# A change to a kernel

A Trainium2 kernel in raw Bass. Each change is traced through the code before it is run; then its result is given, and at the end why.

## The inputs

From the reference program:

~~~python
kernel_name = 'mk_gnn_ffn_d1_gnn_r32_8a2679'
~~~

The reference program's inputs, by name, type and shape:

~~~text
x: float32 [3125, 256]
src: int32 [53125]
dst: int32 [53125]
L0_gnn_W: float32 [256, 256]
L0_ffn_router_w: float32 [8, 256]
L0_ffn_w1: float32 [8, 256, 256]
L0_ffn_b1: float32 [8, 256]
L0_ffn_w2: float32 [8, 256, 256]
L0_ffn_b2: float32 [8, 256]
~~~

## The kernel

This version passes the check below. Parts that the changes do not touch are left out, as marked.

~~~python
import concourse.bass as bass
from concourse import mybir
from contextlib import ExitStack
F32 = mybir.dt.float32
F16 = mybir.dt.float16
BF16 = mybir.dt.bfloat16
I32 = mybir.dt.int32
U32 = mybir.dt.uint32
ALU = mybir.AluOpType
ACT = mybir.ActivationFunctionType
AXX = mybir.AxisListType.X
P = 128
def gnn_moe(nc, x, src, dst, W, router_w, w1, b1, w2, b2, out):
    N, D = x.shape
    E = src.shape[0]
    NE = router_w.shape[0]
    KD = D // P
    NT = -(-N // P)
    NP = NT * P
# ... lines 20 to 22 left out
    GPT = P // GROUP
    NG = NT * GPT
    J = 3
    WIN = J * P
    COLS = GROUP * NT
    BT = 5
    NB = NT // BT
    HG = NG // 2
    EC = 104
    EQ = 4
    NCH = EC * EQ
    EP = NCH * P
    TAB = EP + 4 * P
    PADNODE = NP
    PADVAL = float(PADNODE * NP + PADNODE)
# ... lines 38 to 44 stand in the diff
        def sb(name, shape, dt):
            return ctx.enter_context(nc.sbuf_tensor(name, shape, dt))
        def sem(name):
            return ctx.enter_context(nc.semaphore(name))
        X = sb("X", [P, NT, D], F32)
        identf = sb("identf", [P, P], F32)
        identh = sb("identh", [P, P], F16)
        WT = sb("WT", [P, KD, D], F32)
        rs = sb("rs", [P, NT], F32)
        rs2 = sb("rs2", [P, NT], F32)
# ... lines 55 to 60 stand in the diff
        wpow = sb("wpow", [1, 2], I32)
        deg = sb("deg", [P, NT], F32)
# ... lines 63 to 68 left out
        xT = sb("xT", [P, 5, KD, P], F32)
        Wsb = xT[:, 0:KD, :, :].rearrange("p h k n -> p h (k n)")
        rw = xT[0:NE, KD, :, :].rearrange("p k n -> p (k n)")
        b1s = xT[0:NE, KD + 1, :, :].rearrange("p k n -> p (k n)")
        ARENA = 57600
        arena = sb("arena", [P, ARENA], F16)
        lowhot = arena[:, 0:P * NCH].rearrange("p (j c) -> p j c", c=NCH)
        AT = arena[:, 0:2 * NT * BT * P].rearrange("p (s a k c) -> p s a k c", s=2, a=NT, k=BT)
        o = 2 * NT * BT * P
        H = arena[:, o:o + 2 * NT * D].rearrange("p (s t d) -> p s t d", s=2, t=NT)
# ... lines 79 to 92 stand in the diff
        def lay(base, first, end):
            at = [first]
            def piece(rows, shape, dt):
                n = 1
                for d in shape:
                    n *= d
                size = n * (2 if dt == F16 else 4)
                v = base[0:rows, at[0] // 2:(at[0] + size) // 2]
                at[0] += size
                assert at[0] <= end
                v = v if dt == F16 else v.bitcast(dt)
                if len(shape) == 2:
                    v = v.rearrange("p (a b) -> p a b", b=shape[1])
                if len(shape) == 3:
                    v = v.rearrange("p (a b c) -> p a b c", b=shape[1], c=shape[2])
                return v
            return piece
# ... lines 110 to 120 left out
        highh = early(P, [NCH], F16)
        highhot = early(P, [NT, NCH], F16)
        cmpb = early(P, [NCH], F32)
# ... lines 124 to 131 stand in the diff
        lowwI = late(P, [J, NG], I32)
        keywI = late(P, [J, NG], I32)
        lowk = late(P, [J, NG], F32)
        key = late(P, [J, NG], F32)
        tail = lay(arena, 2 * P * NCH, 2 * ARENA)
        rowm = tail(1, [NCH], F32)
        rowp = tail(1, [NCH], F32)
        grow = tail(P, [2, P], F32)
# ... lines 140 to 146 stand in the diff
        comb = moe(P, [NT, NE], F32)
        top = moe(P, [NT, 8], F32)
        topf = moe(P, [NT, 2], F32)
# ... lines 150 to 158 stand in the diff
        chmax = sb("chmax", [EC, EQ], F32)
        thrg = sb("thrg", [P, 2], F32)
# ... lines 161 to 168 left out
        kwin = sb("kwin", [1, MAXR], F32)
        roundsI = sb("roundsI", [1, 1], I32)
        gbase = sb("gbase", [P, J, NG], F32)
# ... lines 172 to 178 stand in the diff
        iota8 = sb("iota8", [P, NT, NE], F32)
        lt3 = sb("lt3", [P, NT], F32)
        done = sb("done", [1, 1], F32)
        bank = [ctx.enter_context(nc.psum_tensor(f"bank{i}", [P, 512], F32)) for i in range(8)]
# ... lines 183 to 189 left out
        s_v = sem("vector_chain")
# ... lines 191 to 194 left out
        s_mb = sem("prefix_maxima_spread")
# ... lines 196 to 199 left out
        s_rounds = sem("rounds_ready")
# ... lines 201 to 209 left out
        s_xn = sem("normalised_rows_ready")
        s_tr = sem("row_transposes_in_psum")
        s_xT = sem("row_transposes_copied")
# ... lines 213 to 219 left out
        s_wb = sem("feature_range_scale_spread")
# ... lines 221 to 226 left out
        s_cnt = sem("counts_in_psum")
# ... lines 228 to 232 left out
        s_aa = sem("aggregates_added")
        s_b1e = sem("pair_biases_ready")
        s_window = sem("window_starts_seen")
        s_lg1 = sem("tile_logits_in_psum")
        s_round_end = sem("round_done")
# ... lines 238 to 244 stand in the diff
        s_exd = sem("exponentials_ready")
        s_comb = sem("combine_ready")
        s_cT = sem("combine_transposes_in_psum")
# ... lines 248 to 254 stand in the diff
        s_yd = sem("expert_outputs_added")
        s_out = sem("outputs_written")
        block = ctx.enter_context(nc.Block())
        HR = 5
        CB = 2
        TB = 2
        AR = 5
        TPR = NT * BT
        AGR = NB * NT
        AB = NT // BT
        assert AB == BT == 5 and GPT == 8
        FREE_Y = 2 * BT
        HALFC = BT * P // 2
# ... lines 268 to 273 stand in the diff
        def row_slot(q):
            return bank[q][:, 0:D]
        def feat_slot(q):
            return bank[q][:, D:2 * D]
        def feature_loop(eng, rows, features):
            AHEAD = 2
            for q in range(AHEAD):
                rows(0, q)
            with eng.Fori(0, NT // 5 - 1) as i:
                for q in range(5):
                    n = q + AHEAD
                    rows(i + n // 5 if n >= 5 else i, n % 5)
                    features(i, q)
            for q in range(5):
                if q + AHEAD < 5:
                    rows(NT // 5 - 1, q + AHEAD)
                features(NT // 5 - 1, q)
# ... lines 291 to 300 left out
        def _(sp):
# ... lines 302 to 311 left out
            sp.dma_start(rw, router_w).then_inc(s_w, 16)
            sp.dma_start(b1s, b1).then_inc(s_w, 16)
# ... lines 314 to 317 left out
            sp.dma_start(X[0:cut, FULL, :], x[FULL * P:FULL * P + cut, :]).then_inc(s_x, 16)
            sp.dma_start(X[cut:TAIL, FULL, :], x[FULL * P + cut:N, :]).then_inc(s_x, 16)
            sp.wait_ge(s_val, 1)
            sp.wait_ge(s_const, 1)
# ... lines 322 to 339 stand in the diff
                             X[:, t:t + 6, :]).then_inc(s_out, 16)
            sp.wait_ge(s_yd, AR + NE * NT)
            sp.dma_start(out[FULL * P:FULL * P + cut, :], X[0:cut, FULL, :]).then_inc(s_out, 16)
            sp.dma_start(out[FULL * P + cut:N, :], X[cut:TAIL, FULL, :]).then_inc(s_out, 16)
            sp.wait_ge(s_out, 16 * (FULL // 6 + 2))
        @block.gpsimd
        def _(pool):
            pool.memset(edst[96:EC, :], PADNODE).then_inc(s_pad, 1)
            pool.wait_ge(s_pad, 1)
            pool.memset(esrc[96:EC, :], PADNODE).then_inc(s_pad, 1)
            pool.wait_ge(s_pad, 2)
            pool.memset(X[:, FULL, :], 0.0).then_inc(s_pad, 1)
            pool.sem_inc(s_hadd, HR)
            pool.sem_inc(s_aa, AR)
            pool.sem_inc(s_x2, HR)
            n = [0]
            def const(ins):
                n[0] += 1
                ins.then_inc(s_const, 1)
            def iota(tile, pattern, mult):
                const(pool.iota(tile, pattern=pattern, base=0, channel_multiplier=mult,
                                allow_small_or_imprecise_dtypes=True))
            const(pool.memset(padrow[:], PADVAL))
            const(pool.memset(identf[:], 0.0))
            pool.wait_ge(s_const, n[0])
# ... lines 365 to 370 stand in the diff
            iota(kwin[:], [[WIN, MAXR]], 0)
            iota(keytabf[:], [[1, NT], [NT, GROUP]], 0)
            iota(gbase[:], [[0, J], [COLS, NG]], 0)
# ... lines 374 to 391 left out
            with pool.Fori(0, NT // 5) as i:
                for q in range(5):
                    t = i * 5 + q
                    pool.wait_ge(s_hself, t + 1 + HR)
                    xt = X[:, bass.ds(t, 1), :].rearrange("p o d -> p (o d)")
                    pool.tensor_tensor(xt, xt, hself[:, q, :], ALU.add).then_inc(s_hadd, 1)
            R = pool.value_load(roundsI[0:1, 0:1], min_val=1, max_val=MAXR)
            with pool.Fori(0, R) as r:
# ... lines 400 to 403 left out
                with pool.Fori(0, NB) as b:
                    with pool.Fori(0, BT) as k:
                        for q in range(BT):
                            pool.wait_ge(s_ac, r * AGR + b * NT + k * BT + (q + AR + 1))
                            xt = X[:, bass.ds(k * BT + q, 1), :].rearrange("p o d -> p (o d)")
                            pool.tensor_tensor(xt, xt, aggs[:, q, :], ALU.add).then_inc(s_aa, 1)
            pool.wait_ge(s_wg, R * 32 + 32)
            pool.sem_inc(s_window, 1)
            pool.memset(done[:], 0.0).then_inc(s_round_end, 1)
# ... lines 413 to 420 stand in the diff
        def _(act):
            act.sem_inc(s_cc, CB)
            act.sem_inc(s_tc, TB)
# ... lines 424 to 429 stand in the diff
            act.activation(b1T[:], bank[6][:, 64:64 + KD * NE].rearrange("p (k n) -> p k n", k=KD),
                           ACT.Copy).then_inc(s_wTc, 1)
# ... lines 432 to 434 left out
            act.activation(deg[:], bank[7][:, 0:NT], ACT.Sqrt, bias=1.0).then_inc(s_sqrt, 1)
            def copy_rows(i, q):
                act.wait_ge(s_tr, i * 5 + (q + 1 + HR))
                act.activation(xT[:, q, :, :], row_slot(q).rearrange("p (k n) -> p k n", k=KD),
                               ACT.Copy).then_inc(s_xT, 1)
            def copy_features(i, q):
# ... lines 441 to 447 left out
                act.activation(hself[:, q, :], feat_slot(q), ACT.Copy, scale=rs2[:, bass.ds(t, 1)]).then_inc(s_hself, 1)
            act.wait_ge(s_rs, 1)
            feature_loop(act, copy_rows, copy_features)
            def step(r, k, bb, slot, ab, aslot):
                def aggregate(q):
                    n = r * AGR + ab * NT + k * BT + (q + 1)
                    act.wait_ge(s_rs, 1)
                    act.wait_ge(s_ag, n)
                    act.wait_ge(s_aa, n)
                    act.activation(aggs[:, q, :], half_slot(q), ACT.Copy,
                                   scale=rsdown[:, bass.ds(k * BT + q, 1)]).then_inc(s_ac, 1)
                if bb is None:
                    for q in range(BT):
                        aggregate(q)
                    return
                for g in range(GPT):
                    n = r * NG + bb * (BT * GPT) + k * GPT + (g + 1)
                    act.wait_ge(s_cnt, n + RING)
                    act.activation(CNT[:, :, g * GROUP:(g + 1) * GROUP],
                                   bank[g % CB][:, 0:COLS].rearrange("p (a d) -> p a d", a=NT),
                                   ACT.Copy).then_inc(s_cc, 1)
                    if ab is not None and g in AFTER_GROUP:
                        aggregate(AFTER_GROUP[g])
                for b in range(BT):
# ... lines 472 to 474 left out
                    act.activation(AT[:, slot, b * AB:(b + 1) * AB, bass.ds(k, 1), :].rearrange("p a o c -> p a (o c)"),
                                   bank[2 + b % TB][:, :].bitcast(F16)[:, 0:AB * P].rearrange("p (a c) -> p a c", a=AB),
                                   ACT.Copy).then_inc(s_tc, 1)
                    if ab is not None and b in AFTER_BATCH:
                        aggregate(AFTER_BATCH[b])
            act.wait_ge(s_rounds, 1)
            R = act.value_load(roundsI[0:1, 0:1], min_val=1, max_val=MAXR)
# ... lines 482 to 484 left out
            act.activation(lt2[:], lt1[:], ACT.Sqrt).then_inc(s_std, 1)
            with act.Fori(0, NT // 5) as i:
# ... lines 487 to 516 stand in the diff
                ins.then_inc(s_v, 1)
                dve.wait_ge(s_v, count[0])
# ... lines 519 to 521 left out
            dve.scalar_tensor_tensor(eval_[:], fdst[:], float(NP), fsrc[:], ALU.mult, ALU.add).then_inc(s_val, 1)
            dve.wait_ge(s_val, 1)
            dve.tensor_reduce(chmax[:], eval_[:].rearrange("p (q e) -> p q e", q=EQ), AXX, ALU.max).then_inc(s_val, 1)
# ... lines 525 to 530 left out
            dve.tensor_tensor_scan(rowp[:], rowm[:], rowm[:], 0.0, ALU.max, ALU.max).then_inc(s_mrow, 1)
            dve.wait_ge(s_mb, 1)
            dve.wait_ge(s_const, CONSTS)
            link(dve.tensor_scalar(thr[:], thrg[:], float(GROUP * NP), None, ALU.mult))
            for h in range(2):
                link(dve.tensor_scalar(cmpb[0:HG, :], bank[1][0:HG, 0:NCH], thr[0:HG, h:h + 1], None, ALU.is_lt))
                link(dve.tensor_reduce(cg[0:HG, h:h + 1], cmpb[0:HG, :], AXX, ALU.add))
            dve.tensor_copy(cgI[0:HG, :], cg[0:HG, :]).then_inc(s_cg, 1)
# ... lines 539 to 544 stand in the diff
            link(dve.tensor_scalar(highI[:], srcI[:], 7, None, ALU.arith_shift_right))
            dve.tensor_copy(lowh[:], lowI[:])
            link(dve.tensor_copy(highh[:], highI[:]))
            with dve.Fori(0, NT // 5) as i:
                for u in range(5):
                    j = i * 5 + u
                    dve.tensor_scalar(highhot[:, bass.ds(j, 1), :].rearrange("p o c -> p (o c)"), highh[:],
                                      iotaf[:, bass.ds(j, 1)], None, ALU.is_equal).then_inc(s_hots, 1)
# ... lines 553 to 587 left out
            link(dve.tensor_scalar(small[:, 4:5], small[:, 3:4], 0.0, float(EP), ALU.is_gt, ALU.mult))
            link(dve.tensor_tensor(small[:, 5:6], small[:, 4:5], small[:, 0:1], ALU.max))
            link(dve.tensor_scalar(kcmp[:], kwin[:], small[:, 5:6], None, ALU.is_lt))
# ... lines 591 to 602 stand in the diff
                link(dve.tensor_tensor(lt2[:], me, mo, ALU.subtract))
                dve.tensor_scalar(mean[:], lt1[:], 0.5, None, ALU.mult)
                dve.tensor_tensor(rstd[:], ve, vo, ALU.add)
                link(dve.scalar_tensor_tensor(lt3[:], lt2[:], 0.25, lt2[:], ALU.mult, ALU.mult))
                link(dve.scalar_tensor_tensor(lt2[:], rstd[:], 1.0 / D, lt3[:], ALU.mult, ALU.add))
                dve.tensor_scalar(lt1[:], lt2[:], EPS, None, ALU.add).then_inc(s_var, 1)
                dve.wait_ge(s_std, base + 1)
                link(dve.reciprocal(rstd[:], lt2[:]))
            def normalise(base, i, q):
                t = i * 5 + q
                dve.wait_ge(s_tr, base * NT + t + 1)
                if base:
                    dve.wait_ge(s_x2, t + 1)
                xt = X[:, bass.ds(t, 1), :].rearrange("p o d -> p (o d)")
                dve.tensor_scalar(xn[:, q, :], xt, mean[:, bass.ds(t, 1)], rstd[:, bass.ds(t, 1)],
                                  ALU.subtract, ALU.mult).then_inc(s_xn, 1)
            def split_features(i, q):
                t = i * 5 + q
                dve.wait_ge(s_hself, t + 1 + HR)
                part = H[:, :, bass.ds(t, 1), :].rearrange("p s o d -> p s (o d)")
# ... lines 623 to 628 stand in the diff
            dve.tensor_tensor(rs2[:], rs[:], rs[:], ALU.mult)
            dve.tensor_scalar(rsdown[:], rs[:], scaleb[:, 1:2], None, ALU.mult)
            dve.tensor_scalar(rsup[:], rs[:], scaleb[:, 0:1], None, ALU.mult).then_inc(s_rs, 1)
# ... lines 632 to 640 left out
            R = dve.value_load(roundsI[0:1, 0:1], min_val=1, max_val=MAXR)
            KR = 3
            with dve.Fori(0, R) as r:
# ... lines 644 to 658 left out
                with dve.Fori(0, NT) as t:
                    for g in range(GPT):
                        col = t * GPT + g
                        dve.wait_ge(s_cnt, r * NG + t * GPT + (g + 1))
                        for j in range(J):
                            dve.tensor_scalar(hotlow[:, g % RING, j, :], iotah[:], lowk[:, j, bass.ds(col, 1)],
                                              None, ALU.is_equal)
# ... lines 666 to 681 stand in the diff
            link(dve.tensor_tensor(probs[:], probs[:], wide8(lt1[:]), ALU.mult))
            for t in range(NT):
                last = dve.max(top[:, t, :], probs[:, t, :])
            link(last)
            for t in range(NT):
                last = dve.max_index(topi[:, t, :], top[:, t, :], probs[:, t, :])
# ... lines 688 to 691 left out
            dve.reciprocal(rowr[:], lt2[:])
            dve.tensor_tensor(hot1[:], iota8[:], wide8(topf[:, :, 0]), ALU.is_equal)
# ... lines 694 to 719 stand in the diff
            pe.sem_inc(s_cnt, RING)
            pe.sem_inc(s_tr, HR)
            pe.sem_inc(s_y, FREE_Y)
            pe.wait_ge(s_const, CONSTS)
            pe.wait_ge(s_val, 2)
            for q in range(EQ):
                last = mm(bank[0][0:1, q * EC:(q + 1) * EC], chmax[:, q:q + 1], identf[0:EC, 0:EC], start=True, stop=True)
            last.then_inc(s_row, 1)
            for q in range(EQ):
# ... lines 729 to 735 stand in the diff
                    pe.transpose(bank[5][:, k * D + h * P:k * D + (h + 1) * P], Wsb[:, h, k * P:(k + 1) * P], identf[:])
            for k in range(KD):
                pe.transpose(bank[6][:, k * NE:(k + 1) * NE], rw[:, k * P:(k + 1) * P], identf[0:NE, 0:NE])
                last = pe.transpose(bank[6][:, 64 + k * NE:64 + (k + 1) * NE], b1s[:, k * P:(k + 1) * P], identf[0:NE, 0:NE])
            last.then_inc(s_wT, 1)
            pe.wait_ge(s_wmax, 2)
            for m in range(2):
# ... lines 743 to 749 stand in the diff
            for n, col in enumerate((fdst[:, EQ * P - 1:EQ * P], fdst[:, 0:1], unsorted[:])):
                last = mm(bank[0][0:1, NG + n * EC:NG + (n + 1) * EC], col, identf[0:EC, 0:EC], start=True, stop=True)
            last.then_inc(s_strow, 1)
# ... lines 753 to 756 left out
            mm(bank[7][:, 0:NT], zerosh[:], zerosh[:, 0:NT], start=False, stop=True).then_inc(s_deg, 1)
            def transpose_rows(base, i, q):
                pe.wait_ge(s_xn, base * NT + i * 5 + (q + 1))
                for k in range(KD):
                    last = pe.transpose(row_slot(q)[:, k * P:(k + 1) * P], xn[:, q, k * P:(k + 1) * P], identf[:])
                last.then_inc(s_tr, 1)
# ... lines 763 to 765 left out
            def features(i, q):
                pe.wait_ge(s_xT, i * 5 + (q + 1))
                for k in range(KD):
                    last = mm(feat_slot(q), xT[:, q, k, :], WT[:, k, :], start=(k == 0), stop=(k == KD - 1))
# ... lines 770 to 774 left out
            def step(r, k, bb, slot, ab, aslot):
# ... lines 776 to 791 left out
                for g in range(GPT):
# ... lines 793 to 795 left out
                    for j in range(J):
                        last = mm(bank[g % CB][:, 0:COLS], hotlow[:, g % RING, j, :], hotkey[:, g % RING, j, :],
# ... lines 798 to 802 left out
                for b in range(BT):
                    n = r * TPR + bb * NT + k * BT + (b + 1)
                    pe.wait_ge(s_tc, n + (1 if b == 0 else 0))
                    for u in range(AB):
                        last = pe.transpose(bank[2 + b % TB][:, :].bitcast(F16)[:, u * P:(u + 1) * P],
# ... lines 808 to 812 left out
            R = pe.value_load(roundsI[0:1, 0:1], min_val=1, max_val=MAXR)
            with pe.Fori(0, R) as r:
                pe.wait_ge(s_wg, r * 32 + 32)
                pe.wait_ge(s_tc, r * TPR + TB)
                for j in range(J):
                    for h in range(2):
                        c = (j % 2) * NG + h * HG
                        last = pe.transpose(bank[2 + j // 2][:, c:c + HG], wrows[0:HG, h, j * P:(j + 1) * P],
                                            identf[0:HG, 0:HG])
                last.then_inc(s_wt, 1)
                blocks(pe, r, step)
            def route(i, q):
                pe.wait_ge(s_xT, NT + i * 5 + (q + 1))
                for k in range(KD):
                    last = mm(bank[7][:, bass.ds(i * (5 * NE) + q * NE, NE)], xT[:, q, k, :], rwT[:, k, :],
# ... lines 828 to 878 stand in the diff
    import concourse.bacc as _bacc
# ... lines 880 to 892 left out
~~~

## The check

Each version is built for the chip and then run in the instruction-level simulator with its race detector on. The run must end, and the outputs must be finite and agree with the reference within bounds. A version can fail by a data race, a semaphore race, a deadlock, NaN or inf, wrong values, a read of memory that it has not written, or a refusal by the build. The simulator fills memory that was never written with NaN and refuses most reads of bytes that still belong to an earlier tile. The race detector takes semaphore waits and drains, with what follows from them, as order. Queue order serves between TensorE's matmuls and transposes, except in the row-tile case below; on another engine it does not order a compute instruction's write after an earlier compute instruction's read, whatever the distance. It also counts as data races, when nothing orders them, two engines on one PSUM bank and 32-partition quadrant, reads included; two matmuls from different row tiles of one tiling mode into one bank and quadrant; and two Pool instructions in which different Q7 cores both read or both write the same 16 partitions, the cores being counted from each operand's start partition. A wait on an engine's compute instruction covers its earlier compute instructions. Most reads of SBUF or PSUM bytes last written under another tensor's name are refused, padding included.

## Change 1, to the kernel above

~~~diff
--- before.py
+++ after.py
@@ -38,7 +38,7 @@
     MAXR = -(-EP // WIN)
     RING = 4
     EPS = 1e-5
-    CONSTS = 14
+    CONSTS = 15
     assert NT % BT == 0 and NB % 2 == 1 and EP >= E and KD == 2 and NT * P == NP
     ctx = ExitStack()
     with ctx:
@@ -55,6 +55,12 @@
         rsup = sb("rsup", [P, NT], F32)
         rsdown = sb("rsdown", [P, NT], F32)
         wmax = sb("wmax", [P, 2], F32)
+        emax = sb("emax", [P, 2, 2 * NE], F32)
+        etop = sb("etop", [2 * NE, 4], F32)
+        eexp = sb("eexp", [2 * NE, 2], I32)
+        epow = sb("epow", [2 * NE, 4], I32)
+        ediag = sb("ediag", [2 * NE, 4, 2 * NE], F32)
+        bmax = sb("bmax", [2 * NE, 2], F32)
         scaleb = sb("scaleb", [P, 2], F32)
         wtop = sb("wtop", [1, 4], F32)
         wexp = sb("wexp", [1, 1], I32)
@@ -79,14 +85,15 @@
         o += 2 * NT * D
         CNT = arena[:, o:o + NT * P].rearrange("p (a d) -> p a d", a=NT)
         assert o + NT * P <= ARENA and P * NCH <= ARENA
-        x2T = arena[:, 0:2 * KD * NP].bitcast(F32).rearrange("p (k n) -> p k n", k=KD)
-        o = 2 * KD * NP
-        hid = arena[:, o:o + 2 * 2 * KD * BT * P].bitcast(F32).rearrange("p (s k n) -> p s k n", s=2, k=KD)
-        o += 2 * 2 * KD * BT * P
-        w1s = arena[:, o:o + 2 * 2 * KD * D].bitcast(F32).rearrange("p (s k n) -> p s k n", s=2, k=KD)
-        o += 2 * 2 * KD * D
-        w2s = arena[:, o:o + 2 * 2 * KD * D].bitcast(F32).rearrange("p (s k n) -> p s k n", s=2, k=KD)
-        assert o + 2 * 2 * KD * D <= ARENA
+        taken = [0]
+        def half(parts, cols):
+            taken[0] += parts * cols
+            return arena[:, taken[0] - parts * cols:taken[0]]
+        x2 = half(2 * KD, NP).rearrange("p (s k n) -> p s k n", s=2, k=KD)
+        hid = half(4 * KD, BT * P).rearrange("p (s m k n) -> p s m k n", s=2, m=2, k=KD)
+        hidf = half(2 * 4, BT * P // 2).bitcast(F32).rearrange("p (u n) -> p u n", u=4)
+        wparts = half(2 * 2 * 2 * KD, D).rearrange("p (m s o w) -> p m s o w", m=2, s=2, o=2)
+        MOE = 2 * taken[0]
         wrows = sb("wrows", [P, 2, WIN], F32)
         SECOND = 43600
         second = sb("second", [P, SECOND // 2], F16)
@@ -124,8 +131,11 @@
         keytabf = early(P, [NT, GROUP], F32)
         kcmp = early(1, [MAXR], F32)
         late = lay(second, 0, SECOND)
+        aggs = late(P, [5, D], F32)
+        wf = second[:, 5 * D * 2:5 * D * 2 + 2 * NE * 2 * KD * D].bitcast(F32).rearrange(
+            "p (e o w) -> p e o w", e=NE, o=2)
+        assert (5 * D + NE * 2 * KD * D) * 4 <= SECOND
         hself = late(P, [5, D], F32)
-        aggs = late(P, [5, D], F32)
         hotlow = late(P, [RING, J, P], F16)
         hotkey = late(P, [RING, J, COLS], F16)
         winI = late(P, [J, NG], I32)
@@ -140,7 +150,7 @@
         gscan = tail(P, [2, P], F32)
         bound = tail(1, [NG + 3 * EC], F32)
         diff = tail(1, [NG], F32)
-        moe = lay(arena, 2 * (2 * KD * NP + 2 * 2 * KD * BT * P + 8 * KD * D), 2 * ARENA)
+        moe = lay(arena, MOE, 2 * ARENA)
         b2s = moe(NE, [D], F32)
         logits = moe(P, [NT, NE], F32)
         probs = moe(P, [NT, NE], F32)
@@ -150,9 +160,15 @@
         rowr = moe(P, [NT], F32)
         hot1 = moe(P, [NT, NE], F32)
         hot2 = moe(P, [NT, NE], F32)
-        cring = moe(P, [5, NE], F32)
-        cT = moe(NE, [5 * P], F32)
+        combs = moe(P, [NT, NE], F32)
+        cT = moe(NE, [NT * P], F32)
         b1e = moe(P, [2, KD], F32)
+        spread = moe(P, [4, 2 * NE], F32)
+        gdown = moe(P, [NE], F32)
+        ydown = moe(P, [NE], F32)
+        hup = moe(P, [2, 1], F32)
+        gel = moe(P, [2, 1], F32)
+        wup = moe(P, [2, 2], F32)
         topi = moe(P, [NT, 8], U32)
         padrow = sb("padrow", [1, TAB - EP], F32)
         unsorted = sb("unsorted", [EC, 1], F32)
@@ -172,7 +188,7 @@
         keytab = sb("keytab", [P, NT, GROUP], F16)
         iotaf = sb("iotaf", [P, P], F32)
         iotah = sb("iotah", [P, P], F16)
-        ones = sb("ones", [1, P], F32)
+        ones = sb("ones", [2 * NE, P], F32)
         zerosh = sb("zerosh", [P, P], F16)
         rwT = sb("rwT", [P, KD, NE], F32)
         b1T = sb("b1T", [P, KD, NE], F32)
@@ -238,7 +254,6 @@
         s_vr = sem("vector_chain_in_rounds")
         s_stat = sem("tile_statistics_done")
         s_x2 = sem("normalised_rows_kept")
-        s_cring = sem("combine_rows_ready")
         s_lg = sem("logits_in_psum")
         s_lgc = sem("logits_copied")
         s_ex = sem("shifted_logits_ready")
@@ -248,7 +263,18 @@
         s_cTc = sem("combine_transposes_copied")
         s_bias = sem("bias_terms_in_psum")
         s_biasd = sem("bias_terms_added")
-        s_ew = [sem(f"expert_weights_loaded{i}") for i in range(2)]
+        s_ew = sem("expert_weights_loaded")
+        s_emax = sem("largest_expert_weights_ready")
+        s_erow = sem("largest_expert_weights_in_psum")
+        s_epow = sem("powers_of_two_ready")
+        s_espread = sem("powers_of_two_in_psum")
+        s_es = sem("powers_of_two_copied")
+        s_whi = sem("first_weight_parts_ready")
+        s_wlo = sem("second_weight_parts_ready")
+        s_xhi = sem("first_row_parts_ready")
+        s_xlo = sem("second_row_parts_ready")
+        s_hhi = sem("first_hidden_parts_ready")
+        s_hlo = sem("second_hidden_parts_ready")
         s_hid = sem("hidden_in_psum")
         s_gelu = sem("hidden_ready")
         s_y = sem("expert_outputs_in_psum")
@@ -268,6 +294,10 @@
         AFTER_GROUP = {3: 0, 5: 1, 7: 2}
         AFTER_BATCH = {1: 3, 3: 4}
         EARLIER = [4, 0, 0, 0, 1]
+        XUP = float(1 << 11)
+        CTB = -(-NT // 4)
+        YB = -(-NT // 2)
+        EXPO1 = float(127 + 15 + 126)
         EXPO = float(127 + 15 + 126 - (D.bit_length() - 1))
         def half_slot(q):
             return bank[4 + q % 4][:, 0:D]
@@ -322,18 +352,18 @@
             tab = edge_table.rearrange("n o -> (n o)")
             sp.dma_start(tab[0:EP].rearrange("(p c) -> p c", c=EQ * P), eval_[:]).then_inc(s_table, 16)
             sp.dma_start(tab[EP:TAB].rearrange("(p c) -> p c", p=1), padrow[:]).then_inc(s_table, 16)
-            def load_expert(e, slot):
-                for ten, dram in ((w1s, w1), (w2s, w2)):
-                    sp.dma_start(ten[:, slot, :, :], dram[bass.ds(e, 1), :, :].rearrange(
-                        "o (k p) c -> p (o k) c", p=P)).then_inc(s_ew[slot], 16)
+            sp.wait_ge(s_rounds, 1)
+            R = sp.value_load(roundsI[0:1, 0:1], min_val=1, max_val=MAXR)
+            sp.wait_ge(s_cnt, R * NG + RING)
+            def load_expert(e):
+                for o, dram in enumerate((w1, w2)):
+                    sp.dma_start(wf[:, bass.ds(e, 1), o, :].rearrange("p a (k c) -> p (a k) c", k=KD),
+                                 dram[bass.ds(e, 1), :, :].rearrange("a (k p) c -> p (a k) c", p=P)).then_inc(s_ew, 16)
+            load_expert(0)
+            with sp.Fori(1, NE) as e:
+                load_expert(e)
             sp.wait_ge(s_round_end, 1)
             sp.dma_start(b2s[:], b2).then_inc(s_b2, 16)
-            load_expert(0, 0)
-            load_expert(1, 1)
-            with sp.Fori(1, NE // 2) as i:
-                for slot in range(2):
-                    sp.wait_ge(s_y, FREE_Y + (i - 1) * (2 * NT) + (slot + 1) * NT)
-                    load_expert(i * 2 + slot, slot)
             for t in range(0, FULL, 6):
                 sp.wait_ge(s_yd, AR + (NE - 1) * NT + t + 6)
                 sp.dma_start(out[t * P:(t + 6) * P, :].rearrange("(t p) c -> p t c", p=P),
@@ -365,6 +395,7 @@
             const(pool.affine_select(out=identf[:], in_=identf[:], compare_op=ALU.not_equal, fill=1.0,
                                      base=0, pattern=[[-1, P]], channel_multiplier=1))
             const(pool.memset(ones[:], 1.0))
+            const(pool.memset(bmax[:], 0.0))
             const(pool.memset(zerosh[:], 0.0))
             iota(iotaf[:], [[1, P]], 0)
             iota(thrg[:], [[HG, 2]], 1)
@@ -413,8 +444,7 @@
             with pool.Fori(0, NT // 5) as i:
                 for q in range(5):
                     t = i * 5 + q
-                    pool.wait_ge(s_xT, NT + t + 1)
-                    pool.tensor_copy(x2T[:, :, bass.ds(t * P, P)], xT[:, q, :, :])
+                    pool.wait_ge(s_xn, NT + t + 1)
                     xt = X[:, bass.ds(t, 1), :].rearrange("p o d -> p (o d)")
                     pool.tensor_tensor(xt, xt, xn[:, q, :], ALU.add).then_inc(s_x2, 1)
         @block.scalar
@@ -424,6 +454,7 @@
             act.sem_inc(s_ac, AR)
             act.sem_inc(s_gelu, 4)
             act.sem_inc(s_hself, HR)
+            act.sem_inc(s_xhi, HR)
             act.wait_ge(s_wT, 1)
             act.activation(WT[:], bank[5][:, :].rearrange("p (k n) -> p k n", k=KD), ACT.Copy).then_inc(s_wTc, 1)
             act.activation(rwT[:], bank[6][:, 0:KD * NE].rearrange("p (k n) -> p k n", k=KD), ACT.Copy).then_inc(s_wTc, 1)
@@ -487,30 +518,63 @@
                 for q in range(5):
                     t = i * 5 + q
                     act.wait_ge(s_tr, NT + t + 1 + HR)
-                    act.wait_ge(s_x2, t + 1)
+                    act.wait_ge(s_xlo, t + 1)
                     act.activation(xT[:, q, :, :], row_slot(q).rearrange("p (k n) -> p k n", k=KD),
                                    ACT.Copy).then_inc(s_xT, 1)
+                    act.activation(x2[:, 0, :, bass.ds(t * P, P)], row_slot(q).rearrange("p (k n) -> p k n", k=KD),
+                                   ACT.Copy, scale=XUP).then_inc(s_xhi, 1)
             act.wait_ge(s_ex, 1)
             act.activation(probs[:], logits[:], ACT.Exp).then_inc(s_exd, 1)
-            with act.Fori(0, NT // 5) as i:
-                act.wait_ge(s_cT, i + 1)
-                act.activation(cT[:, 0:3 * P], bank[5][0:NE, 0:3 * P], ACT.Copy)
-                act.activation(cT[:, 3 * P:5 * P], bank[6][0:NE, 0:2 * P], ACT.Copy).then_inc(s_cTc, 1)
-            with act.Fori(0, NE // 2) as i:
-                act.wait_ge(s_gelu, i * (8 * NB) + 4)
-                act.activation(b1e[:], b1T[:, :, bass.ds(i * 2, 2)].rearrange("p f e -> p e f"), ACT.Copy).then_inc(s_b1e, 1)
-                act.wait_ge(s_b1e, i + 1)
+            def split_weights(e, slot):
+                act.activation(b1e[:, slot, :], b1T[:, :, bass.ds(e, 1)].rearrange("p f e -> p (f e)"),
+                               ACT.Copy).then_inc(s_b1e, 1)
+                act.activation(hup[:, slot, :], spread[:, 1, bass.ds(e, 1)], ACT.Copy).then_inc(s_b1e, 1)
+                act.activation(gel[:, slot, :], gdown[:, bass.ds(e, 1)], ACT.Copy).then_inc(s_b1e, 1)
+                for o in range(2):
+                    act.activation(wup[:, slot, o:o + 1], spread[:, 0, bass.ds(e + o * NE, 1)], ACT.Copy).then_inc(s_b1e, 1)
+                act.wait_ge(s_b1e, e * 5 + 5)
+                for o in range(2):
+                    act.activation(wparts[:, slot, 0, o, :], wf[:, bass.ds(e, 1), o, :].rearrange("p a w -> p (a w)"),
+                                   ACT.Copy, scale=wup[:, slot, o:o + 1]).then_inc(s_whi, 1)
+            act.wait_ge(s_es, 1)
+            act.wait_ge(s_ew, 16 * 2 * NE)
+            split_weights(0, 0)
+            for b in range(CTB):
+                act.wait_ge(s_cT, b + 1)
+                n = min(4, NT - 4 * b) * P
+                act.activation(cT[:, b * 4 * P:b * 4 * P + n], bank[b][0:NE, 0:n], ACT.Copy).then_inc(s_cTc, 1)
+            def expert_pair(i, last_pair):
                 for m in range(2 * NB):
+                    def first_part(u):
+                        f, th = u // 2, u % 2
+                        act.wait_ge(s_gelu, i * (8 * NB) + (m * 4 + u + 1 + 4))
+                        act.activation(hid[:, 0, m % 2, f, th * HALFC:(th + 1) * HALFC], hidf[:, u, :],
+                                       ACT.Copy, scale=hup[:, m // NB, :]).then_inc(s_hhi, 1)
+                    if m % NB == 0:
+                        act.wait_ge(s_wlo, i * 4 + (m // NB * 2 + 2))
                     act.wait_ge(s_y, i * (2 * NT) + (m * BT + BT))
                     for u in range(4):
                         act.wait_ge(s_hid, i * (8 * NB) + (m * 4 + u + 1))
-                        f, th = u // 2, u % 2
-                        act.activation(hid[:, m % 2, f, th * HALFC:(th + 1) * HALFC], bank[u][:, 0:HALFC],
-                                       ACT.Gelu, bias=b1e[:, m // NB, f:f + 1]).then_inc(s_gelu, 1)
+                        act.wait_ge(s_hlo, i * (8 * NB) + (m * 4 + u + 1))
+                        act.activation(hidf[:, u, :], bank[u][:, 0:HALFC], ACT.Gelu,
+                                       bias=b1e[:, m // NB, u // 2:u // 2 + 1],
+                                       scale=gel[:, m // NB, :]).then_inc(s_gelu, 1)
+                        if u:
+                            first_part(u - 1)
+                    first_part(3)
+                    if m == 1:
+                        split_weights(i * 2 + 1, 1)
+                    if m == NB + 1 and not last_pair:
+                        split_weights(i * 2 + 2, 0)
+            with act.Fori(0, NE // 2 - 1) as i:
+                expert_pair(i, False)
+            expert_pair(NE // 2 - 1, True)
         @block.vector
         def _(dve):
             dve.sem_inc(s_yd, AR)
             dve.sem_inc(s_hc, HR)
+            dve.sem_inc(s_xlo, HR)
+            dve.sem_inc(s_hlo, 4)
             count = [0]
             def link(ins):
                 count[0] += 1
@@ -539,6 +603,10 @@
             dve.wait_ge(s_w, 48)
             dve.tensor_reduce(wmax[:, 0:1], Wsb.rearrange("p h c -> p (h c)"), AXX, ALU.max).then_inc(s_wmax, 1)
             dve.tensor_reduce(wmax[:, 1:2], Wsb.rearrange("p h c -> p (h c)"), AXX, ALU.min).then_inc(s_wmax, 1)
+            dve.tensor_reduce(bmax[0:NE, 0:1], b1s, AXX, ALU.max)
+            link(dve.tensor_reduce(bmax[0:NE, 1:2], b1s, AXX, ALU.min))
+            link(dve.tensor_scalar(bmax[0:NE, 1:2], bmax[0:NE, 1:2], -1.0, None, ALU.mult))
+            link(dve.tensor_tensor(bmax[0:NE, 0:1], bmax[0:NE, 0:1], bmax[0:NE, 1:2], ALU.max))
             dve.wait_ge(s_srcT, 1)
             link(dve.tensor_copy(srcI[:], bank[2][:, 0:NCH]))
             dve.tensor_scalar(lowI[:], srcI[:], P - 1, None, ALU.bitwise_and)
@@ -591,12 +659,15 @@
             link(dve.tensor_reduce(small[:, 6:7], kcmp[:], AXX, ALU.add))
             link(dve.tensor_scalar(small[:, 7:8], small[:, 6:7], 1.0, None, ALU.max))
             dve.tensor_copy(roundsI[:], small[:, 7:8]).then_inc(s_rounds, 1)
-            def layernorm(base):
+            def statistics(seen=None):
                 with dve.Fori(0, NT // 5) as i:
                     for u in range(5):
                         t = i * 5 + u
+                        if seen is not None:
+                            seen(t)
                         dve.bn_stats(stats[:, bass.ds(t, 1), :].rearrange("p o s -> p (o s)"),
                                      X[:, bass.ds(t, 1), :].rearrange("p o d -> p (o d)")).then_inc(s_stat, 1)
+            def layernorm(base):
                 dve.wait_ge(s_stat, base * NT + NT)
                 me, mo, ve, vo = (stats[:, :, c] for c in (1, 4, 2, 5))
                 dve.tensor_tensor(lt1[:], me, mo, ALU.add)
@@ -623,6 +694,7 @@
                 dve.scalar_tensor_tensor(part[:, 1, :], feat_slot(q), rsup[:, bass.ds(t, 1)], part[:, 0, :],
                                          ALU.mult, ALU.subtract).then_inc(s_hc, 1)
             dve.wait_ge(s_x, 16 * (FULL // 6 + 2))
+            statistics()
             layernorm(0)
             dve.wait_ge(s_sqrt, 1)
             link(dve.reciprocal(rs[:], deg[:]))
@@ -666,16 +738,52 @@
                             last = dve.tensor_scalar(hotkey[:, g % RING, j, :], keytab[:].rearrange("p a d -> p (a d)"),
                                                      key[:, j, bass.ds(col, 1)], None, ALU.is_equal)
                         last.then_inc(s_hot, 1)
+            dve.wait_ge(s_ew, 16 * 2 * NE)
+            for o in range(2):
+                dve.tensor_reduce(emax[:, 0, o * NE:(o + 1) * NE], wf[:, :, o, :], AXX, ALU.max)
+                last = dve.tensor_reduce(emax[:, 1, o * NE:(o + 1) * NE], wf[:, :, o, :], AXX, ALU.min)
+            link(last)
+            link(dve.tensor_scalar(emax[:, 1, :], emax[:, 1, :], -1.0, None, ALU.mult))
+            dve.tensor_tensor(emax[:, 0, :], emax[:, 0, :], emax[:, 1, :], ALU.max).then_inc(s_emax, 1)
+            statistics(lambda t: dve.wait_ge(s_aa, R * AGR + (t + AR + 1 - NT)))
             dve.wait_ge(s_round_end, 1)
             layernorm(1)
-            with dve.Fori(0, NT // 5) as i:
+            def second_part(i, q):
+                t = i * 5 + q
+                dve.wait_ge(s_xhi, t + 1 + HR)
+                dve.scalar_tensor_tensor(x2[:, 1, :, bass.ds(t * P, P)], xT[:, q, :, :], XUP,
+                                         x2[:, 0, :, bass.ds(t * P, P)], ALU.mult, ALU.subtract).then_inc(s_xlo, 1)
+            for q in range(5):
+                normalise(1, 0, q)
+            with dve.Fori(0, NT // 5 - 1) as i:
                 for q in range(5):
-                    normalise(1, i, q)
+                    second_part(i, q)
+                    normalise(1, i + 1, q)
+            for q in range(5):
+                second_part(NT // 5 - 1, q)
+            dve.wait_ge(s_erow, 1)
+            link(dve.tensor_reduce(etop[:, 0:1], bank[5][0:2 * NE, 0:P], AXX, ALU.max))
+            link(dve.scalar_tensor_tensor(etop[:, 1:2], etop[:, 0:1], float(D), bmax[:, 0:1], ALU.mult, ALU.add))
+            link(dve.tensor_scalar(eexp[:], etop[:, 0:2].bitcast(I32), 23, None, ALU.arith_shift_right))
+            link(dve.tensor_copy(etop[:, 2:4], eexp[:]))
+            link(dve.tensor_scalar(etop[:, 2:4], etop[:, 2:4], -1.0, EXPO1, ALU.mult, ALU.add))
+            link(dve.tensor_scalar(etop[:, 0:2], etop[:, 2:4], 253.0, float(1 << 23), ALU.min, ALU.mult))
+            link(dve.tensor_scalar(etop[:, 2:4], etop[:, 0:2], -1.0, 254.0 * (1 << 23), ALU.mult, ALU.add))
+            link(dve.tensor_copy(epow[:], etop[:]))
+            for c in range(4):
+                last = dve.tensor_scalar(ediag[:, c, :], identf[0:2 * NE, 0:2 * NE], epow[:, c:c + 1].bitcast(F32),
+                                         None, ALU.mult)
+            last.then_inc(s_epow, 1)
             dve.wait_ge(s_lg, 1)
             link(dve.tensor_copy(logits[:], bank[7][:, 0:NT * NE].rearrange("p (t e) -> p t e", t=NT)))
             link(dve.tensor_reduce(rowr[:], logits[:], AXX, ALU.max))
             wide8 = lambda a: a.unsqueeze(2).to_broadcast([P, NT, NE])
             dve.tensor_tensor(logits[:], logits[:], wide8(rowr[:]), ALU.subtract).then_inc(s_ex, 1)
+            dve.wait_ge(s_espread, 1)
+            link(dve.tensor_copy(spread[:], bank[6][:, 0:4 * 2 * NE].rearrange("p (c e) -> p c e", c=4)))
+            dve.tensor_tensor(ydown[:], spread[:, 3, 0:NE], spread[:, 2, NE:2 * NE], ALU.mult)
+            dve.tensor_scalar(gdown[:], spread[:, 2, 0:NE], 1.0 / XUP, None, ALU.mult).then_inc(s_es, 1)
+            dve.wait_ge(s_es, 1)
             dve.wait_ge(s_exd, 1)
             link(dve.tensor_reduce(rowr[:], probs[:], AXX, ALU.add))
             link(dve.reciprocal(lt1[:], rowr[:]))
@@ -694,26 +802,48 @@
             link(dve.tensor_tensor(hot2[:], iota8[:], wide8(topf[:, :, 1]), ALU.is_equal))
             link(dve.tensor_tensor(hot1[:], hot1[:], hot2[:], ALU.add))
             link(dve.tensor_tensor(hot1[:], hot1[:], probs[:], ALU.mult))
-            link(dve.tensor_tensor(comb[:], hot1[:], wide8(rowr[:]), ALU.mult))
+            dve.tensor_tensor(comb[:], hot1[:], wide8(rowr[:]), ALU.mult).then_inc(s_comb, 1)
+            dve.wait_ge(s_comb, 1)
+            dve.tensor_tensor(combs[:], comb[:], ydown[:].unsqueeze(1).to_broadcast([P, NT, NE]), ALU.mult)
+            def second_weights(e, slot):
+                for o in range(2):
+                    dve.wait_ge(s_whi, e * 2 + (o + 1))
+                    dve.scalar_tensor_tensor(wparts[:, slot, 1, o, :], wf[:, bass.ds(e, 1), o, :].rearrange("p a w -> p (a w)"),
+                                             wup[:, slot, o:o + 1], wparts[:, slot, 0, o, :],
+                                             ALU.mult, ALU.subtract).then_inc(s_wlo, 1)
+            second_weights(0, 0)
             dve.wait_ge(s_x2, NT + HR)
-            with dve.Fori(0, NT // 5) as i:
-                for q in range(5):
-                    ins = dve.tensor_copy(cring[:, q, :], comb[:, bass.ds(i * 5 + q, 1), :].rearrange("p o e -> p (o e)"))
-                ins.then_inc(s_cring, 1)
-                for q in range(5):
-                    t = i * 5 + q
-                    dve.wait_ge(s_bias, t + 1)
-                    xt = X[:, bass.ds(t, 1), :].rearrange("p o d -> p (o d)")
-                    dve.tensor_tensor(xt, xt, row_slot(q), ALU.add).then_inc(s_biasd, 1)
-            dve.wait_ge(s_biasd, NT)
-            with dve.Fori(0, NE // 2) as i:
+            for b in range(YB):
+                dve.wait_ge(s_bias, b + 1)
+                n = min(2, NT - 2 * b)
+                dve.tensor_tensor(X[:, 2 * b:2 * b + n, :], X[:, 2 * b:2 * b + n, :],
+                                  bank[b % 7][:, 0:n * D].rearrange("p (t d) -> p t d", d=D), ALU.add).then_inc(s_biasd, 1)
+            dve.wait_ge(s_biasd, YB)
+            def expert_pair(i, last_pair):
+                def second_hidden(m):
+                    for u in range(4):
+                        f, th = u // 2, u % 2
+                        dve.wait_ge(s_hhi, i * (8 * NB) + (m * 4 + u + 1))
+                        part = hid[:, :, m % 2, f, th * HALFC:(th + 1) * HALFC]
+                        dve.scalar_tensor_tensor(part[:, 1, :], hidf[:, u, :], hup[:, m // NB, :], part[:, 0, :],
+                                                 ALU.mult, ALU.subtract).then_inc(s_hlo, 1)
+                second_hidden(0)
                 for m in range(2 * NB):
+                    if m == 1:
+                        second_weights(i * 2 + 1, 1)
+                    if m == NB + 1 and not last_pair:
+                        second_weights(i * 2 + 2, 0)
+                    if m + 1 < 2 * NB:
+                        second_hidden(m + 1)
                     for q in range(BT):
                         dve.wait_ge(s_y, i * (2 * NT) + (m * BT + q + 1 + FREE_Y))
                         t = (m % NB) * BT + q
                         dve.scalar_tensor_tensor(X[:, t, :], half_slot(q),
-                                                 comb[:, t, bass.ds(i * 2 + m // NB, 1)], X[:, t, :],
+                                                 combs[:, t, bass.ds(i * 2 + m // NB, 1)], X[:, t, :],
                                                  ALU.mult, ALU.add).then_inc(s_yd, 1)
+            with dve.Fori(0, NE // 2 - 1) as i:
+                expert_pair(i, False)
+            expert_pair(NE // 2 - 1, True)
         @block.tensor
         def _(pe):
             mm = pe.matmul
@@ -729,7 +859,7 @@
                 last = pe.transpose(bank[2][:, q * EC:(q + 1) * EC], fsrc[:, q * P:(q + 1) * P], identf[0:EC, 0:EC])
             last.then_inc(s_srcT, 1)
             pe.wait_ge(s_mrow, 1)
-            mm(bank[1][:, 0:NCH], ones[:], rowp[:], start=True, stop=True).then_inc(s_mb, 1)
+            mm(bank[1][:, 0:NCH], ones[0:1, :], rowp[:], start=True, stop=True).then_inc(s_mb, 1)
             pe.wait_ge(s_w, 48)
             for k in range(KD):
                 for h in range(KD):
@@ -743,7 +873,7 @@
                 last = mm(bank[3][0:1, m * P:(m + 1) * P], wmax[:, m:m + 1], identf[:], start=True, stop=True)
             last.then_inc(s_wrow, 1)
             pe.wait_ge(s_ws, 1)
-            mm(bank[4][:, 0:2], ones[:], wpow[:].bitcast(F32), start=True, stop=True).then_inc(s_wb, 1)
+            mm(bank[4][:, 0:2], ones[0:1, :], wpow[:].bitcast(F32), start=True, stop=True).then_inc(s_wb, 1)
             pe.wait_ge(s_start, 1)
             for h in range(2):
                 mm(bank[0][0:1, h * HG:(h + 1) * HG], start[0:HG, h:h + 1], identf[0:HG, 0:HG], start=True, stop=True)
@@ -828,51 +958,63 @@
                               start=(k == 0), stop=(k == KD - 1))
                 last.then_inc(s_lg1, 1)
             pe.wait_ge(s_round_end, 1)
-            with pe.Fori(0, NT // 5) as i:
-                transpose_rows(1, i, 0)
-                for q in range(1, 5):
-                    transpose_rows(1, i, q)
-                    route(i, q - 1)
-                route(i, 4)
-            mm(bank[6][:, 0:8], zerosh[:], zerosh[:, 0:8], start=True, stop=True).then_inc(s_lg, 1)
+            pe.wait_ge(s_emax, 1)
+            mm(bank[5][0:2 * NE, 0:P], emax[:, 0, :], identf[:], start=True, stop=True).then_inc(s_erow, 1)
+            feature_loop(pe, lambda i, q: transpose_rows(1, i, q), route)
+            mm(bank[5][:, 0:8], zerosh[:], zerosh[:, 0:8], start=True, stop=True).then_inc(s_lg, 1)
+            pe.wait_ge(s_epow, 1)
+            mm(bank[6][:, 0:8 * NE], ones[:], ediag[:].rearrange("p c e -> p (c e)"),
+               start=True, stop=True).then_inc(s_espread, 1)
+            pe.wait_ge(s_comb, 1)
+            for t in range(NT):
+                last = pe.transpose(bank[t // 4][0:NE, t % 4 * P:(t % 4 + 1) * P], comb[:, t, :], identf[:])
+                if t % 4 == 3 or t == NT - 1:
+                    last.then_inc(s_cT, 1)
             pe.wait_ge(s_b2, 16)
-            with pe.Fori(0, NT // 5) as i:
-                pe.wait_ge(s_cring, i + 1)
-                for q in range(5):
-                    b, c = (5, q * P) if q < 3 else (6, (q - 3) * P)
-                    last = pe.transpose(bank[b][0:NE, c:c + P], cring[:, q, :], identf[:])
-                last.then_inc(s_cT, 1)
-                pe.wait_ge(s_cTc, i + 1)
-                for q in range(5):
-                    mm(row_slot(q), cT[:, q * P:(q + 1) * P], b2s[:], start=True, stop=True).then_inc(s_bias, 1)
+            for b in range(YB):
+                if b < 7:
+                    pe.wait_ge(s_cTc, CTB if b == 0 else CTB)
+                else:
+                    pe.wait_ge(s_biasd, b - 6)
+                for t in range(2 * b, min(2 * b + 2, NT)):
+                    last = mm(bank[b % 7][:, t % 2 * D:(t % 2 + 1) * D], cT[:, t * P:(t + 1) * P], b2s[:],
+                              start=True, stop=True)
+                last.then_inc(s_bias, 1)
+            PARTS = ((0, 0), (0, 1), (1, 0))
             def hidden(i, m):
                 slot, c = m // NB, m % NB
                 if c == 0:
-                    pe.wait_ge(s_ew[slot], i * 32 + 32)
+                    pe.wait_ge(s_wlo, i * 4 + (slot * 2 + 2))
                 for u in range(4):
                     f, th = u // 2, u % 2
                     pe.wait_ge(s_gelu, i * (8 * NB) + (m * 4 + u + 1))
                     for k in range(KD):
-                        last = mm(bank[u][:, 0:HALFC], w1s[:, slot, k, f * P:(f + 1) * P],
-                                  x2T[:, k, c * BT * P + th * HALFC:c * BT * P + (th + 1) * HALFC],
-                                  start=(k == 0), stop=(k == KD - 1))
+                        for a, (sw, sx) in enumerate(PARTS):
+                            last = mm(bank[u][:, 0:HALFC],
+                                      wparts[:, slot, sw, 0, k * D + f * P:k * D + (f + 1) * P],
+                                      x2[:, sx, k, c * BT * P + th * HALFC:c * BT * P + (th + 1) * HALFC],
+                                      start=(k == 0 and a == 0), stop=(k == KD - 1 and a == 2))
                     last.then_inc(s_hid, 1)
             def outputs(i, m):
                 slot = m // NB
-                pe.wait_ge(s_gelu, i * (8 * NB) + (m * 4 + 4 + 4))
+                pe.wait_ge(s_hlo, i * (8 * NB) + (m * 4 + 4 + 4))
                 for q in range(BT):
                     pe.wait_ge(s_yd, i * (2 * NT) + (m * BT + q + 1 + EARLIER[q]))
                     for k in range(KD):
-                        last = mm(half_slot(q), hid[:, m % 2, k, q * P:(q + 1) * P], w2s[:, slot, k, :],
-                                  start=(k == 0), stop=(k == KD - 1))
+                        for a, (sh, sw) in enumerate(PARTS):
+                            last = mm(half_slot(q), hid[:, sh, m % 2, k, q * P:(q + 1) * P],
+                                      wparts[:, slot, sw, 1, k * D:(k + 1) * D],
+                                      start=(k == 0 and a == 0), stop=(k == KD - 1 and a == 2))
                     last.then_inc(s_y, 1)
-            pe.wait_ge(s_biasd, NT)
-            with pe.Fori(0, NE // 2) as i:
+            def expert_pair(i):
                 hidden(i, 0)
                 for m in range(2 * NB):
                     if m + 1 < 2 * NB:
                         hidden(i, m + 1)
                     outputs(i, m)
+            pe.wait_ge(s_biasd, YB)
+            with pe.Fori(0, NE // 2) as i:
+                expert_pair(i)
 _INS = ["x", "src", "dst", "L0_gnn_W", "L0_ffn_router_w", "L0_ffn_w1", "L0_ffn_b1", "L0_ffn_w2", "L0_ffn_b2"]
 def kernel(**inputs):
     import numpy as _np
~~~

### Trace

1. Hunks in order:
 - `CONSTS` goes from 14 to 15. New SBUF tensors are `emax`, `etop`, `eexp`, `epow`, `ediag` and `bmax`.
 - The arena is laid out again as `x2`, `hid`, `hidf`, `wparts`, with `moe` after them at `MOE`.
 - In `second`, `aggs` moves to byte 0, `wf` is laid over what follows, and `hself` moves behind `aggs`.
 - `moe` gains `combs`, a longer `cT`, `spread`, `gdown`, `ydown`, `hup`, `gel` and `wup`. `ones` gets 2*NE rows.
 - Semaphores: `s_cring` goes, `s_ew` becomes one, and `s_emax` to `s_hlo` are new.
 - SP loads all experts into `wf` once `s_cnt` is full. Pool adds a memset and waits on `s_xn` instead of `s_xT`.
 - ACT writes `x2` part 0, splits weights, copies `cT` from banks 0 onward and splits the gelu output.
 - DVE adds `bmax`, `emax`, second parts, the power chain on bank 5, `spread` from bank 6, and a bias add by pairs.
 - PE adds a matmul into bank 5, moves the dummy matmul from bank 6 to bank 5, writes bank 6 from `ediag`, and runs three-part matmuls.

2. Sizes. `KD == 2` gives D = 256. `AB == BT == 5` and `AB = NT // BT` give NT = 25, so NP = 3200. `iota8` and the eight-wide `max` suit NE = 8. Arena halves: `x2` 12800, `hid` 5120, `hidf` 2560, `wparts` 4096, total 24576, so `MOE` = 49152 of 115200 bytes. `cT` adds 12800 bytes there, so room remains. `wf` covers bytes 5120 to 37888, under 43600.

3. `CONSTS`: exactly one `const(...)` is added, the memset of `bmax`. The count agrees. `bmax` rows beyond NE stay 0, which the reads of 2*NE rows need.

4. Does the load of `wf` overwrite `hotlow`, `hotkey` or `lowk` still in use? SP waits `s_cnt, R * NG + RING`, with `RING` pre-added by PE, so all count matmuls are complete. Those matmuls follow the DVE writes of `hotlow`, which follow its reads of `lowk`. Ordered.

5. Does it overwrite `hself` while Pool still reads it? Pool's self loop precedes its round adds. The counts depend on ACT's copies of `CNT`, and ACT interleaves `aggregate`, which waits `s_aa` at n. For n above 5 that needs a round add by Pool, hence a finished self loop. Steps with both a block and an earlier block to aggregate exist when NB = 5, though `blocks` is left out. What the early layout held under the new place of `hself` is left out too.

6. Statistics with `seen`: tile 0 waits R*125 + 6 - 25, which with AR = 5 is add number R*125 - 24, the first of the last sweep. Tile 24 waits for add R*125. Each X tile is final before `bn_stats` reads it.

7. Row loop, tile t in slot q. `feature_loop` transposes tiles 0 and 1 first. `normalise` for 0..4 waits `s_tr` at 26..30, which HR plus the first pass's 25 already meets. ACT writes `xT` after `s_xlo >= t + 1`; HR covers t = 0..4, and t = 5 needs second part 0. DVE's `second_part(0)` waits `s_xhi` of tile 0. `normalise` of tile 5 follows it, so PE's reuse of bank 0 comes after ACT's second read of that bank. PE has issued `route` of tile 2 before the transpose of tile 5, so ACT's reuse of `xT` slot 0 is safe. No cycle; the last trip, 20..24, drains likewise.

8. Bank 5. PE: `mm(bank[5][0:2 * NE, 0:P], emax[:, 0, :], identf[:], ...).then_inc(s_erow, 1)` writes partitions 0..15, columns 0..127. Shapes agree: [128,16] transposed times [128,128]. PE has waited `s_round_end`, so ACT's aggregate reads of banks 4..7 are over. Row slots use banks 0..4 and `route` uses bank 7, so nothing in the loop touches bank 5.

9. Next on PE after the loop: `mm(bank[5][:, 0:8], zerosh[:], zerosh[:, 0:8], start=True, stop=True).then_inc(s_lg, 1)`. It writes columns 0..7 on all 128 partitions of the same bank. On DVE, `tensor_reduce(etop[:, 0:1], bank[5][0:2 * NE, 0:P], AXX, ALU.max)` reads columns 0..127, partitions 0..15, after `s_erow`. Is the dummy write held until that read is done?

10. Waits on PE between `s_erow` and the dummy are `s_xn` in `transpose_rows` and `s_xT` in `route`. The highest `s_xn`, 2*NT, comes from `normalise` of tile 24, before DVE's last five second parts. The highest `s_xT`, 2*NT, comes from ACT's copy for tile 24, held by `s_xlo >= 25`, that is by second part 19. DVE's reduce comes after `second_part` of tile 24, which itself waits ACT's `s_xhi` for tile 24, issued after that `s_xT`.

11. So when `s_xT` reaches 50, PE may finish `route` of tile 24 and run the dummy, while DVE still has second parts to do and then reads bank 5. The first later PE wait on DVE's chain is `pe.wait_ge(s_epow, 1)`, placed after the dummy. DVE's own `s_lg` wait comes after the reduce. No semaphore path joins the read and the dummy write in either direction.

12. Both touch bank 5, quadrant 0, columns 0..7. The Trainium skill's PSUM page says a TensorE write and a VectorE read of one bank and quadrant must be kept apart by a semaphore, and that the hardware does not arbitrate. It is an overlap of bytes as well: zeros replace eight of the 128 maxima. In the old text the dummy used bank 6, which no such read shared.

13. Remaining places, briefly. Bank 6 for `spread` is written after `s_epow` and read by DVE after `s_espread`. Bias matmuls reach bank 6 at b = 6, after `s_cTc >= CTB`; those copies follow `s_comb`, later on DVE than the `spread` copy. `cT` banks 0..6 likewise follow `s_comb`. `hidf` slot u is rewritten only after `s_hlo` of the previous m, and `hid` by two-slot parity after `s_y`. These close.

14. Weighing: the layouts, counts and loops hold where they are printed. The unordered pair on bank 5, the dummy matmul against the max reduce, stands on every schedule as a missing order and also matches the detector's bank rule. Changed powers of two would come behind it. The forecast is a data race report.

Verdict before the run: it fails with a data race (chance of passing: 5 in 100).

### Result

The version failed with a data race.

~~~text
PsumBankConflict: PSUM bank conflict (core 0): DVE READ(bank5) and the earlier PE WRITE(bank5) both use PSUM bank 5, partitions 0-31, and nothing orders them: the earlier instruction is PE instruction #3126 and engine DVE is only synchronized with PE instructions through #3119.
Prior Instruction I-6399 :  PE Matmult out=[dt.float32@bank5_set:[[512, 128], [1, 8]]] in=[dt.float16@zerosh_set:[[128, 128], [1, 8]], dt.float16@zerosh_set:[[128, 128], [1, 128]]] start_tensor_calc=True stop_tensor_calc=True tile_size=(128, 128) tile_position=(0, 0)  update:S[logits_in_psum]++1
Current Instruction I-3393 : DVE TensorReduce wait:S[largest_expert_weights_in_psum]>=1 out=[dt.float32@etop_set:[[4, 16], [1, 1]]] in=[dt.float32@bank5_set:[[512, 16], [1, 128]]] op=AluOpType.max axis=AxisListType.X  update:S[vector_chain]++1
~~~

## Why change 1 failed

Another version passed the same check. Against the failing version (the hunks that bear on the fault; 5 others are left out):

~~~diff
--- before.py
+++ after.py
@@ -961,7 +966,7 @@
             pe.wait_ge(s_emax, 1)
             mm(bank[5][0:2 * NE, 0:P], emax[:, 0, :], identf[:], start=True, stop=True).then_inc(s_erow, 1)
             feature_loop(pe, lambda i, q: transpose_rows(1, i, q), route)
-            mm(bank[5][:, 0:8], zerosh[:], zerosh[:, 0:8], start=True, stop=True).then_inc(s_lg, 1)
+            mm(bank[6][:, 0:8], zerosh[:], zerosh[:, 0:8], start=True, stop=True).then_inc(s_lg, 1)
             pe.wait_ge(s_epow, 1)
             mm(bank[6][:, 0:8 * NE], ones[:], ediag[:].rearrange("p c e -> p (c e)"),
                start=True, stop=True).then_inc(s_espread, 1)
~~~

After `mm(bank[5][0:2 * NE, 0:P], emax[:, 0, :], identf[:], ...).then_inc(s_erow, 1)`, PE writes the same bank again with `mm(bank[5][:, 0:8], zerosh[:], zerosh[:, 0:8], ...).then_inc(s_lg, 1)`. DVE reads partitions 0-15, columns 0-127, in `tensor_reduce(etop[:, 0:1], bank[5][0:2 * NE, 0:P], ...)` behind only `s_erow` and its earlier waits.

The latest of those, `s_xhi` for tile 24, leads through ACT's `s_tr` wait to PE's transposes of tile 24. After these PE issues `route` for tiles 22, 23 and 24, six matmuls, then the dummy. That likely is the gap from #3119 to #3126. PE's `s_epow` wait, which follows DVE's chain, stands after the dummy, and DVE waits `s_lg` after the reduce. Nothing orders the pair.

The rule is in the message and on the Trainium skill's PSUM page: engines are kept apart by bank and quadrant.

The repair's `mm(bank[6][:, 0:8], ...)` cures it: bank 6 is next written by PE and read only after `s_espread`. The kernel before the change also used bank 6.

By that page a run on a chip could go wrong: overlap raises `PSUM_COLLISION` and corrupts reads; a dummy landing first replaces eight of 128 maxima with zeros. Not run.

The trace in hindsight. Steps 9 to 11 decided it: they named the reduce and the dummy on bank 5, listed PE's waits before the dummy, and found no path in either direction. The recount holds: `s_xlo >= 25` less the preset 5 is 20 second parts, tiles 0 to 19; `s_xT` ends at 50, while second parts 20 to 24 and the reduce may still be to come. The message names that same pair, so it settles the doubt raised in step 9. Step 5 leaned on the left-out `blocks` and on an early layout not printed in full. NE = 8 in step 2 was inferred; the 16 partitions of the read in the message, 2*NE, confirm it.

To carry over. When a change puts a new result in a PSUM bank and moves a dummy matmul into that bank, check that the result's reader on the other engine is waited for before the dummy, not only before the matmul after it.
